# A change to a kernel

A Trainium2 kernel in raw Bass. Each change is traced through the code before it is run; then its result is given, and at the end why.

## The inputs

From the reference program:

~~~python
kernel_name = 'mk_gnn_resnorm_d2_gnn_r64_9df5e3'
~~~

The reference program's inputs, by name, type and shape:

~~~text
x: float32 [100000, 64]
src: int32 [25000]
dst: int32 [25000]
edge_attr_16: float32 [25000, 16]
edge_attr_3: float32 [25000, 3]
L0_gnn_W: float32 [64, 256]
L0_gnn_W_edge: float32 [16, 256]
L0_gnn_att_src: float32 [4, 64]
L0_gnn_att_dst: float32 [4, 64]
L0_gnn_att_edge: float32 [4, 64]
L0_gnn_bias: float32 [256]
L0_gnn_Wp: float32 [256, 64]
L0_gnn_bp: float32 [64]
L0_gnn_gamma: float32 [64]
L0_gnn_beta: float32 [64]
L1_gnn_Wd1: float32 [3, 64]
L1_gnn_bd1: float32 [64]
L1_gnn_g1: float32 [64]
L1_gnn_b1: float32 [64]
L1_gnn_Wd2: float32 [64, 64]
L1_gnn_bd2: float32 [64]
L1_gnn_g2: float32 [64]
L1_gnn_b2: float32 [64]
L1_gnn_W1: float32 [64, 64]
L1_gnn_W2: float32 [64, 64]
L1_gnn_W3: float32 [64, 64]
~~~

## The kernel

This version passes the check below. Parts that the changes do not touch are left out, as marked.

~~~python
import concourse.bass as bass
from concourse import mybir
from contextlib import ExitStack
N, E, F, H = 100000, 25000, 64, 4
EPS = 1e-5
BIG = 1.0e30
SKIP = 8388608.0
COLS = 512
NODES = 2 * COLS
DENSE = -(-N // NODES)
UNITS = 50
TILES = 4 * UNITS
EP = UNITS * COLS
QR = TILES // 2
PAIRS = UNITS // 2
# ... lines 16 to 22 left out
for _n, _w in (("WT", H * 128), ("Wp", H * 128), ("WeT", H * 16), ("aS", H), ("aD", H), ("aE", H), ("bias", H)):
# ... lines 24 to 28 left out
for _n, _w in (("bp", 1), ("gamma", 1), ("beta", 1), ("g1", 1), ("b1", 1), ("bd2", 1), ("g2", 1), ("b2", 1),
               ("Wd1T", 7), ("Wd2T", 128), ("Wqq", 128), ("Wv", 128), ("ident", 128), ("C", 128),
               ("ind", 2), ("dA", 128), ("dB", 128), ("head", H * 128)):
# ... lines 32 to 34 left out
class Unit:
    def __init__(self, i, off):
        self.i, self.off = i, off
    def back(self, n):
        return Unit(self.i, self.off - n)
    def count(self, n=1):
        return self.i * 4 + (self.off + n)
    def halves(self, n=0):
        return self.i * 2 + (self.off // 2 + n)
# ... lines 44 to 49 left out
    def valid(self, n):
        return not self.static() or 0 <= self.count(0) < n
class EdgeUnit:
    def __init__(self, i, off):
        self.i, self.off = i, off
    def count(self, n=1):
        return self.i * 2 + (self.off + n)
    def halves(self, n=0):
        return self.i + (self.off // 2 + n)
    def next(self):
        return EdgeUnit(self.i, self.off + 1)
    def valid(self, n):
        return not isinstance(self.i, int) or 0 <= self.count(0) < n
def atleast(eng, sem, value):
    if not isinstance(value, int) or value > 0:
        eng.wait_ge(sem, value)
# ... lines 66 to 87 left out
def slots(eng, total, skew, body, ahead=0):
# ... lines 89 to 96 left out
def gnn(nc, x, gidx, drow, dblk, eaT, ea3, p64, p128, out):
    x1 = nc.dram_tensor("x1_table", [N, F], fp32, kind="Internal").ap()
    logit_rows = nc.dram_tensor("logit_rows", [CH, EP], fp32, kind="Internal").ap()
    weight_rows = nc.dram_tensor("weight_rows", [24, EP], bf16, kind="Internal").ap()
    mask_rows = nc.dram_tensor("mask_rows", [3, EP], bf16, kind="Internal").ap()
    target_rows = nc.dram_tensor("target_rows", [128, TILES * F], fp32, kind="Internal").ap()
    with ExitStack() as ctx:
        def sb(name, shape, dt=fp32):
            return ctx.enter_context(nc.sbuf_tensor(name, shape, dt))
        def sem(name):
            return ctx.enter_context(nc.semaphore(name))
        def places(ph, phase):
            def buffer(name, shape, dt=fp32):
                return ph.enter_context(nc.sbuf_tensor(f"{phase}_{name}", shape, dt))
            def semaphore(name):
                return ph.enter_context(nc.semaphore(f"{phase}_{name}"))
            return buffer, semaphore
        bank = [ctx.enter_context(nc.psum_tensor(f"bank{i}", [128, COLS], fp32)) for i in range(8)]
        prm64 = sb("prm64", [64, W64])
        prm = sb("prm", [128, W128])
        gix = sb("gix", [128, UNITS * 8], i32)
        XT = sb("XT", [128, EP])
        def c64(n):
            return prm64[:, P64[n][0]:P64[n][1]]
        def c128(n):
            return prm[:, P128[n][0]:P128[n][1]]
        ident, Cm = c128("ident"), c128("C")
        Mstack = sb("Mstack", [128, H, F])
        Mblk = sb("Mblk", [128, 128])
        Wal = sb("Wal", [128, CH])
        WalE = sb("WalE", [16, CH])
        c0 = sb("c0", [128, 1])
        c0x = sb("c0x", [128, 1])
        ncbeta = sb("ncbeta", [128, 1])
        CG = sb("CG", [128, 128])
        Wd1 = sb("Wd1", [7, 128])
        b2row = sb("b2row", [1, 128])
        b2part = sb("b2part", [1, 128], bf16)
        b2rest = sb("b2rest", [1, 128])
# ... lines 136 to 142 stand in the diff
            "params_loaded", "products_made", "products_copied", "beta_projected", "zeroed", "indices_loaded"))
        with nc.Block() as block:
            @block.sync
# ... lines 146 to 151 left out
            def _(pe):
                pe.wait_ge(s_prm, 32)
                WT, Wp, WeT = (c64(n).rearrange("c (h k) -> c h k", h=H) for n in ("WT", "Wp", "WeT"))
                for h in range(H):
                    nc.tensor.matmul(bank[0][:, h * F:(h + 1) * F], WT[:, h, :], Wp[:, h, 0:F],
                                     start=True, stop=True)
                    nc.tensor.matmul(bank[1][:, 0:F], WT[:, h, :], Wp[:, h, 0:F], start=(h == 0), stop=(h == H - 1))
                for h in range(H):
                    nc.tensor.matmul(bank[2][:, h:h + 1], WT[:, h, :], c64("aS")[:, h:h + 1], start=True, stop=True)
                    nc.tensor.matmul(bank[2][:, 4 + h:5 + h], WT[:, h, :], c64("aD")[:, h:h + 1], start=True, stop=True)
                    nc.tensor.matmul(bank[3][0:16, h:h + 1], WeT[:, h, :], c64("aE")[:, h:h + 1], start=True, stop=True)
                for h in range(H):
                    nc.tensor.matmul(bank[4][:, 0:1], Wp[:, h, :], c64("bias")[:, h:h + 1],
                                     start=(h == 0), stop=(h == H - 1))
                nc.tensor.matmul(bank[5][:, 0:1], Cm, c128("beta"), start=True, stop=True)
                nc.tensor.matmul(bank[0][0:1, 256:384], c128("bd2"), Cm, start=True, stop=True)
                nc.tensor.matmul(bank[6][0:7, 0:128], c128("Wd1T"), Cm, start=True, stop=True)
                nc.tensor.matmul(bank[7][:, 0:128], c128("Wd2T"), Cm, start=True, stop=True).then_inc(s_pe0, 1)
                pe.wait_ge(s_ev0, 2)
                nc.tensor.matmul(bank[5][:, 3:4], Mblk[:, :], c128("beta"), start=True, stop=True).then_inc(s_pe1, 1)
            @block.vector
            def _(dve):
                nc.vector.memset(Mblk[:, :], 0.0)
                nc.vector.memset(b2parts[:, :, :], 0.0)
                nc.vector.memset(Wal[:, :], 0.0)
# ... lines 177 to 183 stand in the diff
                nc.vector.tensor_copy(Mblk[64:128, 64:128], bank[1][64:128, 0:F])
                nc.vector.tensor_copy(Wal[0:64, 0:4], bank[2][0:64, 0:4])
                nc.vector.tensor_copy(Wal[64:128, 0:4], bank[2][64:128, 4:8])
                nc.vector.tensor_copy(Wal[64:128, 8:12], bank[2][64:128, 0:4]).then_inc(s_ev0, 1)
                dve.wait_ge(s_ev0, 1)
                nc.vector.tensor_tensor(Wal[64:128, 8:12], Wal[64:128, 8:12], bank[2][64:128, 4:8], ALU.add)
                nc.vector.tensor_copy(WalE[:, 0:4], bank[3][0:16, 0:4])
                nc.vector.tensor_copy(WalE[:, 4:8], bank[3][0:16, 0:4])
                nc.vector.tensor_tensor(c0[:, :], bank[4][:, 0:1], c128("bp"), ALU.add)
                nc.vector.tensor_scalar(ncbeta[:, :], bank[5][:, 0:1], -1.0, None, ALU.mult)
                nc.vector.tensor_scalar(minus[:, :], ident, -1.0, None, ALU.mult)
                nc.vector.tensor_scalar(CG[:, :], Cm, c128("gamma"), None, ALU.mult)
                nc.vector.memset(ones[:, :], 1.0)
                nc.vector.tensor_copy(Wd1[:, :], bank[6][0:7, 0:128])
                nc.vector.tensor_copy(Wd2[:, :], bank[7][:, 0:128])
                nc.vector.tensor_scalar(c128("Wqq")[0:64, :], c128("Wqq")[0:64, :], -1.0, None, ALU.mult).then_inc(s_ev0, 1)
                for k in range(3):
                    src = b2row if k % 2 == 0 else b2rest
                    if k == 0:
                        nc.vector.tensor_copy(b2row[:, :], bank[0][0:1, 256:384]).then_inc(s_b2, 1)
                        dve.wait_ge(s_b2, 1)
                    spread = src[:, :].unsqueeze(1).to_broadcast([1, 4, 128])
                    nc.vector.tensor_copy(b2parts[32 * k:32 * k + 1, :, :], spread)
# ... lines 207 to 214 left out
                nc.vector.tensor_tensor(c0x[:, :], c0[:, :], bank[5][:, 3:4], ALU.subtract)
        with ExitStack() as ph:
# ... lines 217 to 236 left out
            pT, pH, pR, pA = bank[0], bank[1], bank[2], bank[3]
            pG, pX, pP = [bank[4], bank[5]], bank[6], bank[7]
# ... lines 239 to 250 left out
            def node_rows(table, u):
# ... lines 252 to 254 left out
                else:
                    t = table[bass.ds(u.count(0) * NODES, NODES), :]
# ... lines 257 to 259 left out
            def _(sp):
# ... lines 261 to 263 left out
                def store(u):
# ... lines 265 to 270 left out
                def load_attributes(e):
                    atleast(sp, l_made, e.count(-1))
                    sp.dma_start(eab[e.off % 2][:, :], eaT[:, bass.ds(e.count(0) * COLS, COLS)])\
                        .then_inc(ea_loaded[e.off % 2], 16)
                def store_logits(e):
                    sp.wait_ge(l_copied, e.count(1))
                    sp.dma_start(logit_rows[:, bass.ds(e.count(0) * COLS, COLS)], lrow[e.off % 2][:, :])\
                        .then_inc(l_stored[e.off % 2], 16)
                def slot(u):
# ... lines 280 to 289 left out
                    if u.back(5).valid(DENSE):
                        store(u.back(5))
                slots(sp, DENSE, 6, slot, ahead=4)
# ... lines 293 to 296 left out
            def _(pool):
                def stage_sources(e):
                    if e.valid(UNITS):
                        atleast(pool, gathered[e.off % 2], e.halves(0) * 128)
                        nc.gpsimd.tensor_copy(stage[e.off % 2][:, 0:4], gix[:, bass.ds(e.count(0) * 8, 4)])\
                            .then_inc(sources_staged, 1)
                def stage_targets(e):
                    nc.gpsimd.tensor_copy(stage[e.off % 2][:, 4:8], gix[:, bass.ds(e.count(0) * 8 + 4, 4)])\
                        .then_inc(targets_staged, 1)
                def gather(e, js):
                    a = e.off % 2
                    for j in js:
                        pool.indirect_dma_start(
                            out=pairs[a][:, j % 4, F * (j // 4):F * (j // 4) + F], out_offset=None, in_=x,
                            in_offset=bass.IndirectOffsetOnAxis(ap=stage[a][:, j:j + 1], axis=0))\
# ... lines 312 to 320 left out
                def slot(u):
# ... lines 322 to 327 left out
            def _(pe):
# ... lines 329 to 339 left out
                def centre(u):
                    pe.wait_ge(h_made, u.count(1))
                    atleast(pe, sq_made, u.count(0))
                    nc.tensor.matmul(pH[:, :], Cm, hb[u.off % 2][:, :], start=True, stop=True).then_inc(hc_made, 1)
                def variance(u):
# ... lines 345 to 351 left out
                def to_rows(u):
                    b = u.off % 2
                    atleast(pe, scaled, u.count(-1))
                    for j in range(4):
                        c = slice(j * 128, (j + 1) * 128)
                        nc.tensor.matmul(pG[b][:, c], hc[b][:, c], CG[:, :], start=True, stop=True)
# ... lines 358 to 363 left out
                def turn_pairs(e):
                    a = e.off % 2
                    pe.wait_ge(gathered[a], e.halves(1) * 128)
# ... lines 367 to 370 left out
                def logits(e):
                    a = e.off % 2
                    pe.wait_ge(pair_copied, e.count(1))
                    pe.wait_ge(ea_loaded[a], e.halves(1) * 16)
# ... lines 375 to 377 left out
                def slot(u):
# ... lines 379 to 395 left out
            def _(act):
                def copy_x(u):
                    act.wait_ge(xt_made, u.count(1))
                    atleast(act, g_rows_made, u.count(-3))
                    nc.scalar.activation(xT[u.off % 4][:, :], pT[:, :], ACT.Identity, bias=c128("beta")).then_inc(x_copied, 1)
                def elu_parts(u):
                    b = u.off % 2
                    act.wait_ge(p_made, u.count(1))
                    atleast(act, g_made, u.count(-1))
                    nc.scalar.activation(ex[b][:, :], pP[:, :], ACT.Exp, bias=c0x[:, :])
                    nc.scalar.activation(rl[b][:, :], pP[:, :], ACT.Relu, bias=c0x[:, :]).then_inc(e_made, 1)
                def square(u):
                    b = u.off % 2
                    act.wait_ge(hc_made, u.count(1))
                    atleast(act, g_rows_made, u.count(-1))
                    nc.scalar.activation(sq[b][:, :], pH[:, :], ACT.Square, bias=ncbeta[:, :])
                    nc.scalar.activation(hc[b][:, :], pH[:, :], ACT.Identity, bias=ncbeta[:, :]).then_inc(sq_made, 1)
                def square_y(u):
                    b = u.off % 2
                    act.wait_ge(y_made, u.count(1))
                    atleast(act, y_summed, u.count(-1))
                    nc.scalar.activation(q2[b][:, :, :], yc[u.off % 4][:, :, :], ACT.Square, scale=F ** -0.5).then_inc(y_squared, 1)
                def copy_pairs(e):
                    act.wait_ge(pair_turned, e.count(1))
                    nc.scalar.activation(XT[:, bass.ds(e.count(0) * COLS, COLS)], pA[:, :], ACT.Copy).then_inc(pair_copied, 1)
# ... lines 421 to 425 left out
                def slot(u):
# ... lines 427 to 440 left out
            def _(dve):
                def elu(u):
                    b = u.off % 2
                    dve.wait_ge(e_made, u.count(1))
                    atleast(dve, h_made, u.count(0))
                    nc.vector.scalar_tensor_tensor(gb[:, :], ex[b][:, :], 1.0, rl[b][:, :], ALU.min, ALU.add).then_inc(g_made, 1)
                def residual(u):
                    b = u.off % 2
                    atleast(dve, hc_made, u.count(-1))
                    dve.wait_ge(g_made, u.count(1))
                    nc.vector.tensor_tensor(hb[b][:, :], gb[:, :], xT[u.off % 4][:, :], ALU.add).then_inc(h_made, 1)
                def add_eps(u):
                    dve.wait_ge(var_made, u.count(1))
                    atleast(dve, roots_made, u.count(0))
                    nc.vector.tensor_scalar(v[:, 0:8], pR[:, 0:8], EPS, None, ALU.add).then_inc(v1_made, 1)
                def root(u, k):
# ... lines 457 to 464 left out
                def scale(u):
                    b = u.off % 2
                    dve.wait_ge(roots_made, u.count(1))
                    dve.wait_ge(g_rows_made, u.count(1))
                    atleast(dve, y_made, u.count(0))
                    nc.vector.tensor_tensor(yb[:, :, :], pG[b][:, :].rearrange("p (r f) -> p r f", f=F),
                                            w[:, 0:8].unsqueeze(2).to_broadcast([128, 8, F]), ALU.mult).then_inc(scaled, 1)
                def add_scaled(u):
                    dve.wait_ge(scaled, u.count(1))
                    atleast(dve, out_made, u.count(-3))
                    nc.vector.tensor_tensor(yc[u.off % 4][:, :, :], yb[:, :, :], pX[:, :].rearrange("p (r f) -> p r f", f=F),
                                            ALU.add).then_inc(y_made, 1)
                def sum_squares(u):
                    b = u.off % 2
                    dve.wait_ge(y_squared, u.count(1))
                    atleast(dve, v2_made, u.count(0))
                    nc.vector.tensor_reduce(s2[:, :], q2[b][:, :, :], AX.X, ALU.add).then_inc(y_summed, 1)
# ... lines 482 to 497 left out
                def slot(u):
# ... lines 499 to 501 left out
                    has_roots = u.back(2).valid(DENSE + 2)
# ... lines 503 to 535 left out
        with ExitStack() as ph:
# ... lines 537 to 587 left out
            def _(pe):
                for n, (c0_, c1_, forward, maxima) in enumerate(ROUNDS):
                    groups = [(c0_, maxima), (maxima, c1_)] if maxima else [(c0_, c1_)]
                    pe.wait_ge(ends_made, n + 1)
                    for g, (a, b) in enumerate(groups):
                        for k in range(2):
                            for h in range(2):
                                last = nc.tensor.transpose(bank[2 * g + k][0:b - a, h * QR:(h + 1) * QR],
# ... lines 596 to 598 left out
                    for g, (a, b) in enumerate(groups):
                        for h in range(2):
                            first = h * QR + (0 if forward else 1)
                            last = nc.tensor.transpose(bank[4 + h][0:QR, a:b], chain[0:b - a, g, first:first + QR],
# ... lines 603 to 610 left out
            def _(dve):
# ... lines 612 to 616 left out
                def spread(t, n):
                    return t.unsqueeze(2).to_broadcast([QR, 2, n, 128])
# ... lines 619 to 631 left out
                def segment_scan(n, out_, from_):
# ... lines 633 to 643 left out
                    for g, (a, b) in enumerate(groups):
                        for k in range(2):
                            last = nc.vector.tensor_copy(rowT[0:b - a, g, k, :], bank[2 * g + k][0:b - a, 0:2 * QR])
# ... lines 647 to 663 left out
                    for h in range(2):
                        last = nc.vector.tensor_copy(carry[:, h, c0_:c1_], bank[4 + h][0:QR, c0_:c1_])
# ... lines 666 to 692 left out
                step(nc.vector.tensor_tensor(pre[:, :, :, :], pre[:, :, :, :], spread(lasts[:, :, :], 9), ALU.mult))
                segment_scan(1, tot, pre)
                step(nc.vector.reciprocal(tot[:, :, 8, :], tot[:, :, 8, :]))
                step(nc.vector.tensor_tensor(loop[:, :, :, :], tot[:, :, 4:8, :], spread(tot[:, :, 8, :], 4), ALU.mult))
# ... lines 697 to 704 left out
                step(nc.vector.tensor_tensor(pre[:, :, 0:4, :], pre[:, :, 0:4, :], spread(lasts[:, :, :], 4), ALU.mult))
# ... lines 706 to 710 left out
                step(nc.vector.tensor_tensor(weight[:, :, 4:8, :], peak[:, :, :, :], spread(lasts[:, :, :], 4), ALU.mult))
                step(nc.vector.tensor_copy(part[:, 0, :, :, :], weight[:, :, :, :]))
                step(nc.vector.tensor_tensor(rest[:, :, :, :], weight[:, :, :, :], part[:, 0, :, :, :], ALU.subtract))
                step(nc.vector.tensor_copy(part[:, 1, :, :, :], rest[:, :, :, :]))
                step(nc.vector.tensor_tensor(weight[:, :, :, :], rest[:, :, :, :], part[:, 1, :, :, :], ALU.subtract))
# ... lines 716 to 722 stand in the diff
            start = sbp("start", [128, 1])
            xd = [sbp(f"xd{i}", [128, COLS]) for i in range(4)]
            ex, rl, gb, hb, sq, hc = (sbp(n, [128, COLS]) for n in ("ex", "rl", "gb", "hb", "sq", "hc"))
            yb, q2 = sbp("yb", [128, 8, F]), sbp("q2", [128, 8, F])
            yc = [sbp(f"yc{i}", [128, 8, F]) for i in range(2)]
            xr = [sbp(f"xr{i}", [128, 8, F]) for i in range(2)]
            s2 = sbp("s2", [128, 8])
# ... lines 730 to 736 stand in the diff
            stored = [semp(f"stored{i}") for i in range(2)]
            (spread_made, z_made, z_used, halfway, crossed, summed, xd_copied,
             e_made, g_made, h_made, hc_made, sq_made, var_made, rows_made, v1_made, roots_made, root_steps, scaled,
             yc_made, squared, s_made, v2_made, xr_made, a_staged, b_staged, cleared, flagged) = (semp(n) for n in (
                 "spread_made", "z_made", "z_used", "halfway", "crossed", "summed",
# ... lines 742 to 745 left out
            def columns(u, s):
                return bass.ds(u.count(0) * (-2 * COLS) + ((PAIRS - 1) * 2 * COLS + s * COLS), COLS)
            @block.sync
            def _(sp):
# ... lines 750 to 758 stand in the diff
                    b = u.off % 2
                    sp.wait_ge(xr_made, u.count(1))
                    for s in range(2):
                        at = bass.ds(u.count(0) * (-8 * F) + ((PAIRS - 1) * 8 * F + s * 4 * F), 4 * F)
                        sp.dma_start(target_rows[:, at].rearrange("p (j f) -> p j f", f=F),
                                     xr[b][:, :, :].rearrange("p (j s) f -> p s j f", s=2)[:, s, :, :]).then_inc(stored[b], 16)
                def slot(u):
                    if u.static() and u.count(0) == 0:
                        load(u)
                    if u.back(-1).valid(PAIRS):
                        load(u.back(-1))
                    if u.back(4).valid(PAIRS):
                        store(u.back(4))
                slots(sp, PAIRS, 5, slot)
                for b in range(2):
                    sp.wait_ge(stored[b], 32 * ((PAIRS + 1 - b) // 2))
            @block.gpsimd
            def _(pool):
                def stage_part(u, s, staged):
                    if not u.valid(PAIRS):
                        return
                    atleast(pool, scattered[u.off % 2], u.halves(0) * 128)
                    nc.gpsimd.tensor_copy(stage[u.off % 2][:, 4 * s:4 * s + 4],
                                          first_rows[:, bass.ds(u.count(0) * -8 + ((PAIRS - 1) * 8 + 4 * s), 4)]).then_inc(staged, 1)
                def scatter(u, s):
                    b = u.off % 2
                    for j in range(4):
                        pool.indirect_dma_start(
                            out=x1, out_offset=bass.IndirectOffsetOnAxis(ap=stage[b][:, 4 * s + j:4 * s + j + 1], axis=0),
                            in_=xr[b][:, 2 * j + s, :], in_offset=None, bounds_check=last_row, oob_is_err=False)\
                            .then_inc(scattered[b], 16)
                last_row = pool.alloc_register("last_row")
                pool.reg_mov(last_row, N - 1)
                def slot(u):
                    if u.static() and u.count(0) == 0:
                        stage_part(u, 0, a_staged)
                    u = u.back(4)
                    if not u.valid(PAIRS):
                        return
                    pool.wait_ge(xr_made, u.count(1))
                    pool.wait_ge(a_staged, u.count(1))
                    stage_part(u, 1, b_staged)
                    scatter(u, 0)
                    pool.wait_ge(b_staged, u.count(1))
                    stage_part(u.back(-1), 0, a_staged)
                    scatter(u, 1)
                slots(pool, PAIRS, 5, slot)
                for b in range(2):
# ... lines 807 to 828 stand in the diff
                    nc.tensor.matmul(pH[:, :], Cm, hb[:, :], start=True, stop=True).then_inc(hc_made, 1)
                def variance(u):
                    pe.wait_ge(sq_made, u.count(1))
                    atleast(pe, v1_made, u.count(0))
                    for j in range(4):
                        last = nc.tensor.matmul(pR[:, 2 * j:2 * j + 2], sq[:, j * 128:(j + 1) * 128], c128("ind"),
                                                start=True, stop=True)
                    last.then_inc(var_made, 1)
                def to_rows(u, j):
                    if j == 0:
                        atleast(pe, yc_made, u.count(0))
                    c = slice(j * 128, (j + 1) * 128)
# ... lines 841 to 855 stand in the diff
                def copy_targets(u):
                    atleast(act, rows_made, u.count(-3) * 4)
                    nc.scalar.activation(xd[u.off % 4][0:64, :], XT[64:128, columns(u, 0)], ACT.Identity,
                                         bias=c128("beta")[64:128, :])
                    nc.scalar.activation(xd[u.off % 4][64:128, :], XT[64:128, columns(u, 1)], ACT.Identity,
                                         bias=c128("beta")[64:128, :]).then_inc(xd_copied, 1)
                def elu_parts(u):
                    b = u.off % 2
                    act.wait_ge(summed, u.count(1))
                    atleast(act, g_made, u.count(0))
                    nc.scalar.activation(ex[:, :], ys[b][:, :], ACT.Exp, bias=c0[:, :])
                    nc.scalar.activation(rl[:, :], ys[b][:, :], ACT.Relu, bias=c0[:, :]).then_inc(e_made, 1)
                def square(u):
                    act.wait_ge(hc_made, u.count(1))
                    atleast(act, rows_made, u.count(0) * 4)
                    nc.scalar.activation(sq[:, :], pH[:, :], ACT.Square, bias=ncbeta[:, :])
                    nc.scalar.activation(hc[:, :], pH[:, :], ACT.Identity, bias=ncbeta[:, :]).then_inc(sq_made, 1)
                def square_y(u):
                    act.wait_ge(yc_made, u.count(1))
# ... lines 875 to 902 stand in the diff
                    dve.wait_ge(halfway if s else summed, u.count(1))
                    nc.vector.tensor_copy(start[64 - 64 * s:128 - 64 * s, :], ys[b][64 * s:64 * s + 64, 0:1])\
                        .then_inc(crossed, 1)
                def elu(u):
                    dve.wait_ge(e_made, u.count(1))
                    atleast(dve, h_made, u.count(0))
                    nc.vector.scalar_tensor_tensor(gb[:, :], ex[:, :], 1.0, rl[:, :], ALU.min, ALU.add).then_inc(g_made, 1)
                def residual(u):
                    atleast(dve, hc_made, u.count(0))
                    dve.wait_ge(g_made, u.count(1))
                    dve.wait_ge(xd_copied, u.count(1))
                    nc.vector.tensor_tensor(hb[:, :], gb[:, :], xd[u.off % 4][:, :], ALU.add).then_inc(h_made, 1)
                def add_eps(u):
                    dve.wait_ge(var_made, u.count(1))
                    atleast(dve, roots_made, u.count(0))
                    nc.vector.tensor_scalar(v[:, 0:8], pR[:, 0:8], EPS, None, ALU.add).then_inc(v1_made, 1)
                def sum_squares(u):
# ... lines 920 to 925 left out
                def root(u, k):
# ... lines 927 to 934 left out
                def scale(u):
                    dve.wait_ge(roots_made, u.count(1))
                    dve.wait_ge(rows_made, u.count(1) * 4)
                    atleast(dve, yc_made, u.count(0))
                    nc.vector.tensor_tensor(yb[:, :, :], pG[:, :].rearrange("p (r f) -> p r f", f=F),
                                            w[:, 0:8].unsqueeze(2).to_broadcast([128, 8, F]), ALU.mult).then_inc(scaled, 1)
                def add_scaled(u):
                    dve.wait_ge(scaled, u.count(1))
                    atleast(dve, xr_made, u.count(-1))
                    nc.vector.tensor_tensor(yc[u.off % 2][:, :, :], yb[:, :, :], pC[:, :].rearrange("p (r f) -> p r f", f=F),
                                            ALU.add).then_inc(yc_made, 1)
                def finish(u):
                    b = u.off % 2
                    dve.wait_ge(flagged, u.count(1))
                    atleast(dve, scattered[b], u.halves(0) * 128)
                    atleast(dve, stored[b], u.halves(0) * 32)
                    nc.vector.tensor_tensor(xr[b][:, :, :], yc[b][:, :, :],
                                            wf[:, :].unsqueeze(2).to_broadcast([128, 8, F]), ALU.mult).then_inc(xr_made, 1)
                def flag(u):
                    dve.wait_ge(roots_made, u.count(2))
                    atleast(dve, xr_made, u.count(0))
                    at = bass.ds(u.count(0) * -8 + (PAIRS - 1) * 8, 8)
                    nc.vector.tensor_tensor(wf[:, :].rearrange("p (j s) -> p s j", s=2),
                                            w[:, 8:16].rearrange("p (j s) -> p s j", s=2),
                                            firsts[:, at].rearrange("p (s j) -> p s j", s=2), ALU.mult).then_inc(flagged, 1)
                def slot(u):
                    if u.static() and u.count(0) == 0:
                        nc.vector.memset(v[:, :], 1.0)
                        nc.vector.memset(start[:, :], 0.0).then_inc(cleared, 1)
                        dve.wait_ge(cleared, 1)
                    has_roots = u.back(2).valid(PAIRS + 1)
# ... lines 966 to 1000 stand in the diff
            with ExitStack() as ph:
                sbp, semp = places(ph, "dist")
                ea = [sbp(f"ea{i}", [7, COLS]) for i in range(2)]
# ... lines 1004 to 1008 left out
                pL, pT = [[bank[0], bank[1]], [bank[2], bank[3]]], [bank[4], bank[5]]
# ... lines 1010 to 1015 left out
                def _(sp):
                    def slot(u):
# ... lines 1018 to 1020 left out
                        sp.dma_start(ea[u.off % 2][:, :], ea3[:, bass.ds(u.count(0) * COLS, COLS)])\
                            .then_inc(ea_in[u.off % 2], 16)
                    slots(sp, PAIRS, 3, slot)
                @block.tensor
                def _(pe):
                    def first(u):
                        b = u.off % 2
                        pe.wait_ge(ea_in[b], u.halves(1) * 16)
# ... lines 1029 to 1051 left out
                    def slot(u):
# ... lines 1053 to 1060 left out
                    slots(pe, PAIRS, 3, slot)
                @block.scalar
                def _(act):
                    def square(n, u):
                        act.wait_ge(lin[n], u.count(1))
                        atleast(act, smd[n], u.count(0))
                        nc.scalar.activation(sq[n][:, :, :], pL[n][u.off % 2][:, :].rearrange("p (r f) -> p r f", f=F),
                                             ACT.Square, scale=F ** -0.5).then_inc(sqd[n], 1)
                    def gelu(n, u):
                        act.wait_ge(tnd[n], u.count(1))
                        if n == 0:
                            atleast(act, lin[1], u.count(0))
                            nc.scalar.activation(d1[:, :], pT[0][:, :], ACT.Gelu, bias=c128("b1"), scale=c128("g1"))\
                                .then_inc(gld[0], 1)
                        else:
                            nc.scalar.activation(D[:, bass.ds(u.count(0) * COLS, COLS)], pT[1][:, :], ACT.Gelu,
                                                 bias=c128("b2"), scale=c128("g2")).then_inc(gld[1], 1)
                    def slot(u):
                        if u.valid(PAIRS):
                            square(0, u)
                        if u.back(2).valid(PAIRS):
                            square(1, u.back(2))
# ... lines 1083 to 1086 left out
                    slots(act, PAIRS, 3, slot)
                @block.vector
                def _(dve):
                    def sum_squares(n, u):
                        dve.wait_ge(sqd[n], u.count(1))
                        atleast(dve, vmd[n], u.count(0))
                        nc.vector.tensor_reduce(s2[n][:, :], sq[n][:, :, :], AX.X, ALU.add).then_inc(smd[n], 1)
                    def add_eps(n, u):
                        dve.wait_ge(smd[n], u.count(1))
                        atleast(dve, roots_made, u.count(2 * n))
                        nc.vector.tensor_scalar(v[:, 8 * n:8 * n + 8], s2[n][:, :], EPS, None, ALU.add).then_inc(vmd[n], 1)
                    def root(u, k):
# ... lines 1099 to 1112 left out
                    def slot(u):
# ... lines 1114 to 1116 left out
                        for k in range(1, ROOT_STEPS + 1):
                            if u.back(1).valid(PAIRS + 2):
                                root(u.back(1), k)
# ... lines 1120 to 1123 left out
                        if u.valid(PAIRS):
                            sum_squares(0, u)
                        if u.back(2).valid(PAIRS):
                            sum_squares(1, u.back(2))
                        if u.valid(PAIRS):
                            add_eps(0, u)
# ... lines 1130 to 1132 left out
            with ExitStack() as ph:
# ... lines 1134 to 1136 left out
                mask = [sbp(f"mask{i}", [128, COLS], bf16) for i in range(2)]
# ... lines 1138 to 1143 left out
                sums = [sbp(f"sums{i}", [128, COLS]) for i in range(2)]
# ... lines 1145 to 1164 left out
                def _(sp):
                    def slot(u):
# ... lines 1167 to 1180 left out
                def _(pool):
# ... lines 1182 to 1207 left out
                    def slot(u):
# ... lines 1209 to 1227 left out
                def _(pe):
                    def turn(u):
                        pe.wait_ge(gathered[u.off % 2], u.halves(1) * 64)
                        pe.wait_ge(targets_in[u.off % 2], u.halves(1) * 16)
# ... lines 1232 to 1247 left out
                    def falls(u):
# ... lines 1249 to 1251 left out
                        pe.wait_ge(mask_in[b], u.halves(1) * 32)
# ... lines 1253 to 1256 left out
                    def turn_sums(u):
                        b = u.off % 2
                        pe.wait_ge(summed, u.count(1))
# ... lines 1260 to 1266 left out
                    def slot(u):
# ... lines 1268 to 1277 left out
                def _(act):
# ... lines 1279 to 1290 left out
                    def square(u):
                        act.wait_ge(cen_made, u.count(1))
                        atleast(act, s2_made, u.count(0))
                        nc.scalar.activation(sqr[:, :, :], cen[u.off % 2][:, :, :], ACT.Square, scale=F ** -0.5).then_inc(sqr_made, 1)
                    def slot(u):
# ... lines 1296 to 1303 left out
                def _(dve):
                    def hold(u):
                        b = u.off % 2
                        dve.wait_ge(turned, u.count(1))
                        dve.wait_ge(mask_in[b], u.halves(1) * 32)
# ... lines 1309 to 1312 left out
                    def maxima(u):
# ... lines 1314 to 1316 left out
                        dve.wait_ge(mask_in[b], u.halves(1) * 32)
# ... lines 1318 to 1332 left out
                    def scan_sums(u):
# ... lines 1334 to 1337 left out
                        nc.vector.tensor_tensor_scan(sums[b][:, :], decay[b][:, :], term[b][:, :],
                                                     sums[1 - b][:, COLS - 1:COLS], ALU.mult, ALU.add).then_inc(summed, 1)
# ... lines 1340 to 1349 left out
                    def residual(u):
                        dve.wait_ge(quo_made, u.count(1))
                        atleast(dve, cen_made, u.count(0))
                        nc.vector.tensor_tensor(res[:, :, :], quo[:, :, :],
                                                pD[:, :].rearrange("p (j g) -> p j g", j=4)[:, :, F:2 * F], ALU.add)\
                            .then_inc(res_made, 1)
# ... lines 1356 to 1361 left out
                    def centre(u):
                        dve.wait_ge(nmean_made, u.count(1))
                        atleast(dve, out_made, u.count(-1))
                        nc.vector.tensor_tensor(cen[u.off % 2][:, :, :], res[:, :, :],
                                                nmean[:, :].unsqueeze(2).to_broadcast([128, 4, F]), ALU.add).then_inc(cen_made, 1)
                    def sum_squares(u):
                        dve.wait_ge(sqr_made, u.count(1))
                        nc.vector.tensor_reduce(s2[:, :], sqr[:, :, :], AX.X, ALU.add).then_inc(s2_made, 1)
                    def add_eps(u):
                        dve.wait_ge(s2_made, u.count(1))
                        nc.vector.tensor_scalar(v[:, :], s2[:, :], EPS, None, ALU.add).then_inc(v_made, 1)
                    def root(u, k):
                        if u.valid(UNITS):
                            if k == 1:
                                dve.wait_ge(v_made, u.count(1))
                            root_step(nc, dve, k, v[:, :], w[:, :], ta[:, :], tb[:, :], root_steps, u.count(0), roots_made)
                    def scale(u):
                        b = u.off % 2
                        dve.wait_ge(roots_made, u.count(1))
                        atleast(dve, scattered[b], u.halves(0) * 64)
                        nc.vector.tensor_tensor(orow[b][:, :, :], cen[b][:, :, :], w[:, :].unsqueeze(2).to_broadcast([128, 4, F]),
                                                ALU.mult).then_inc(out_made, 1)
                    def slot(u):
                        if u.static() and u.count(0) == 0:
                            nc.vector.memset(xe[1][64:128, COLS - 1:COLS], 0.0)
                            nc.vector.memset(top[1][:, COLS:COLS + 1], -BIG)
                            nc.vector.memset(sums[1][:, COLS - 1:COLS], 0.0).then_inc(cleared, 1)
# ... lines 1389 to 1425 left out
def _layout(a):
# ... lines 1427 to 1439 left out
    before, after = np.concatenate([edge, d[:-1]]), np.concatenate([d[1:], edge])
# ... lines 1441 to 1466 left out
    head = np.zeros((128, H * 128), np.float32)
# ... lines 1468 to 1495 left out
~~~

## The check

Each version is built for the chip and then run in the instruction-level simulator with its race detector on. The run must end, and the outputs must be finite and agree with the reference within bounds. A version can fail by a data race, a semaphore race, a deadlock, NaN or inf, wrong values, a read of memory that it has not written, or a refusal by the build. The simulator fills memory that was never written with NaN and refuses most reads of bytes that still belong to an earlier tile.

## Change 1, to the kernel above

~~~diff
--- before.py
+++ after.py
@@ -136,7 +136,7 @@
         b2parts = sb("b2parts", [96, 4, 128], bf16)
         ones = sb("ones", [96, 128], bf16)
         Wd2 = sb("Wd2", [128, 128])
-        headsel = sb("headsel", [24, H, 128], bf16)
+        headsel = sb("headsel", [56, H, 128], bf16)
         minus = sb("minus", [128, 128])
         s_b2 = sem("bias_split")
         s_prm, s_pe0, s_ev0, s_pe1, s_z0, s_gix = (sem(n) for n in (
@@ -177,7 +177,9 @@
                 nc.vector.memset(WalE[:, :], 0.0).then_inc(s_z0, 1)
                 dve.wait_ge(s_z0, 1)
                 dve.wait_ge(s_prm, 32)
-                nc.vector.tensor_copy(headsel[:, :, :], c128("head")[0:24, :].rearrange("r (h m) -> r h m", h=H))
+                for s in range(2):
+                    nc.vector.tensor_copy(headsel[32 * s:32 * s + 24, :, :],
+                                          c128("head")[0:24, :].rearrange("r (h m) -> r h m", h=H))
                 dve.wait_ge(s_pe0, 1)
                 nc.vector.tensor_copy(Mstack[:, :, :], bank[0][:, 0:H * F].rearrange("p (h f) -> p h f", h=H))
                 nc.vector.tensor_copy(Mblk[0:64, 0:64], bank[1][0:64, 0:F])
@@ -716,7 +718,7 @@
                 nc.vector.tensor_copy(part[:, 2, :, :, :], weight[:, :, :, :]).then_inc(weights_done, 1)
         with ExitStack() as ph:
             sbp, semp = places(ph, "first")
-            wt = [sbp(f"wt{i}", [24, 2 * COLS], bf16) for i in range(2)]
+            wt = [sbp(f"wt{i}", [56, COLS], bf16) for i in range(2)]
             mask = [sbp(f"mask{i}", [128, COLS], bf16) for i in range(2)]
             zb = [sbp(f"zb{i}", [128, COLS]) for i in range(4)]
             ys = [sbp(f"ys{i}", [128, COLS]) for i in range(2)]
@@ -730,7 +732,7 @@
             v, w, ta, tb = (sbp(n, [128, 16]) for n in ("v", "w", "ta", "tb"))
             wf = sbp("wf", [128, 8])
             stage = [sbp(f"stage{i}", [128, 8], i32) for i in range(2)]
-            pB, pY, pH, pR, pG = [bank[0], bank[1]], bank[2], bank[4], bank[5], bank[6]
+            pB, pY, pH, pR, pG = [bank[0], bank[1]], [bank[2], bank[3]], bank[4], bank[5], bank[6]
             pC = bank[7]
             w_loaded = [semp(f"w_loaded{i}") for i in range(2)]
             scattered = [semp(f"scattered{i}") for i in range(2)]
@@ -750,9 +752,8 @@
                 def load(u):
                     b = u.off % 2
                     atleast(sp, summed, u.count(-1))
-                    sp.dma_start(wt[b][:, :], weight_rows[:, bass.ds(u.count(0) * (-2 * COLS) + (PAIRS - 1) * 2 * COLS, 2 * COLS)])\
-                        .then_inc(w_loaded[b], 16)
                     for s in range(2):
+                        sp.dma_start(wt[b][32 * s:32 * s + 24, :], weight_rows[:, columns(u, s)]).then_inc(w_loaded[b], 16)
                         sp.dma_start(mask[b][64 * s:64 * s + 64, :],
                                      mask_rows[2:3, columns(u, s)].to_broadcast([64, COLS])).then_inc(w_loaded[b], 16)
                 def store(u):
@@ -807,22 +808,20 @@
                     pool.wait_ge(scattered[b], 128 * ((PAIRS + 1 - b) // 2))
             @block.tensor
             def _(pe):
-                def sums(u, n):
-                    b = u.off % 2
+                def spread(u, n):
+                    b, s, h = u.off % 2, 1 - n % 2, n // 2
                     if n == 0:
-                        pe.wait_ge(w_loaded[b], u.halves(1) * 48)
-                    if n < 2 * H:
-                        s, h = 1 - n // H, n % H
-                        atleast(pe, z_made, u.count(0) * (2 * H) + (n - 1))
-                        nc.tensor.matmul(pB[n % 2][:, :], headsel[:, h, :], wt[b][:, s * COLS:(s + 1) * COLS],
-                                         start=True, stop=True).then_inc(spread_made, 1)
-                    if n > 1:
-                        s, h = 1 - (n - 2) // H, (n - 2) % H
-                        if h == 0:
-                            atleast(pe, halfway if s else summed, u.count(0))
-                        pe.wait_ge(z_made, u.count(0) * (2 * H) + (n - 1))
-                        nc.tensor.matmul(pY[64 * s:64 * s + 64, :], Mstack[:, h, :], zb[(n - 2) % 4][:, :],
-                                         start=(h == 0), stop=(h == H - 1)).then_inc(z_used, 1)
+                        pe.wait_ge(w_loaded[b], u.halves(1) * 64)
+                    atleast(pe, z_made, u.count(0) * (2 * H) + (n - 1))
+                    nc.tensor.matmul(pB[n % 2][:, :], headsel[32 * s:32 * s + 24, h, :], wt[b][32 * s:32 * s + 24, :],
+                                     start=True, stop=True).then_inc(spread_made, 1)
+                def head_sum(u, n):
+                    b, s, h = u.off % 2, 1 - n % 2, n // 2
+                    if h == 0:
+                        atleast(pe, halfway if s else summed, u.count(-1))
+                    pe.wait_ge(z_made, u.count(0) * (2 * H) + (n + 1))
+                    nc.tensor.matmul(pY[b][64 * s:64 * s + 64, :], Mstack[:, h, :], zb[n % 4][:, :],
+                                     start=(h == 0), stop=(h == H - 1)).then_inc(z_used, 1)
                 def centre(u):
                     pe.wait_ge(h_made, u.count(1))
                     atleast(pe, sq_made, u.count(0))
@@ -841,15 +840,20 @@
                     nc.tensor.matmul(pG[:, c], hc[:, c], CG[:, :], start=True, stop=True)
                     nc.tensor.matmul(pC[:, c], xd[u.off % 4][:, c], Cm, start=True, stop=True).then_inc(rows_made, 1)
                 def slot(u):
-                    for n in range(2 * H + 2):
-                        if u.valid(PAIRS):
-                            sums(u, n)
-                        if n == 0 and u.back(2).valid(PAIRS):
+                    if u.back(2).valid(PAIRS):
+                        centre(u.back(2))
+                    for h in range(H + 1):
+                        if u.valid(PAIRS) and h < H:
+                            spread(u, 2 * h)
+                            spread(u, 2 * h + 1)
+                        if h == 2 and u.back(2).valid(PAIRS):
                             variance(u.back(2))
-                        if 1 <= n <= 4 and u.back(2).valid(PAIRS):
-                            to_rows(u.back(2), n - 1)
-                        if n == 5 and u.back(1).valid(PAIRS):
-                            centre(u.back(1))
+                        if u.valid(PAIRS) and h > 0:
+                            head_sum(u, 2 * h - 2)
+                            head_sum(u, 2 * h - 1)
+                        if h > 2 and u.back(2).valid(PAIRS):
+                            to_rows(u.back(2), 2 * h - 6)
+                            to_rows(u.back(2), 2 * h - 5)
                 slots(pe, PAIRS, 5, slot)
             @block.scalar
             def _(act):
@@ -875,28 +879,27 @@
                     atleast(act, s_made, u.count(0))
                     nc.scalar.activation(q2[:, :, :], yc[u.off % 2][:, :, :], ACT.Square, scale=F ** -0.5).then_inc(squared, 1)
                 def slot(u):
-                    if u.back(1).valid(PAIRS):
-                        elu_parts(u.back(1))
                     if u.back(3).valid(PAIRS):
                         square_y(u.back(3))
-                    if u.valid(PAIRS):
-                        copy_targets(u)
+                    if u.back(2).valid(PAIRS):
+                        square(u.back(2))
                     if u.back(1).valid(PAIRS):
-                        square(u.back(1))
+                        copy_targets(u.back(1))
+                        elu_parts(u.back(1))
                 slots(act, PAIRS, 5, slot)
             @block.vector
             def _(dve):
                 def product(u, n):
                     dve.wait_ge(spread_made, u.count(0) * (2 * H) + (n + 1))
                     atleast(dve, z_used, u.count(0) * (2 * H) + (n - 3))
-                    nc.vector.tensor_tensor(zb[n % 4][:, :], pB[n % 2][:, :], XT[:, columns(u, 1 - n // H)], ALU.mult)\
+                    nc.vector.tensor_tensor(zb[n % 4][:, :], pB[n % 2][:, :], XT[:, columns(u, 1 - n % 2)], ALU.mult)\
                         .then_inc(z_made, 1)
                 def scan(u, s):
                     b, half = u.off % 2, slice(64 * s, 64 * s + 64)
-                    dve.wait_ge(z_used, u.count(0) * (2 * H) + (2 - s) * H)
+                    dve.wait_ge(z_used, u.count(1) * (2 * H))
                     atleast(dve, e_made, u.count(-1))
                     atleast(dve, crossed, u.count(0) * 2 + (1 - s))
-                    nc.vector.tensor_tensor_scan(ys[b][half, ::-1], mask[b][half, ::-1], pY[half, ::-1], start[half, :],
+                    nc.vector.tensor_tensor_scan(ys[b][half, ::-1], mask[b][half, ::-1], pY[b][half, ::-1], start[half, :],
                                                  ALU.mult, ALU.add).then_inc(halfway if s else summed, 1)
                 def cross(u, s):
                     b = u.off % 2
@@ -966,35 +969,33 @@
                     for n in range(2 * H):
                         if u.valid(PAIRS):
                             product(u, n)
-                        if n == 1 and u.back(1).valid(PAIRS):
-                            elu(u.back(1))
-                        if n == 2 and u.back(1).valid(PAIRS):
-                            residual(u.back(1))
-                        if n == 3:
-                            if u.back(3).valid(PAIRS):
-                                sum_squares(u.back(3))
+                        if n in (1, 3) and u.back(1).valid(PAIRS):
+                            scan(u.back(1), 1 if n == 1 else 0)
+                            cross(u.back(1), 1 if n == 1 else 0)
+                        if n == 3 and u.back(3).valid(PAIRS):
+                            sum_squares(u.back(3))
+                        if n == 5:
+                            if u.back(4).valid(PAIRS):
+                                finish(u.back(4))
                             if u.back(2).valid(PAIRS):
                                 add_eps(u.back(2))
-                        if n == 4 and u.valid(PAIRS):
-                            scan(u, 1)
-                        if n == 5 and u.back(4).valid(PAIRS):
-                            finish(u.back(4))
-                        if n >= 4 and has_roots:
-                            root(u.back(2), 2 * n - 7)
-                        if n == 4 and u.valid(PAIRS):
-                            cross(u, 1)
-                        if n >= 4 and has_roots:
-                            root(u.back(2), 2 * n - 6)
+                        if n >= 5 and has_roots:
+                            root(u.back(2), 2 * n - 9)
+                            root(u.back(2), 2 * n - 8)
+                    if u.back(1).valid(PAIRS):
+                        elu(u.back(1))
+                    if has_roots:
+                        root(u.back(2), 7)
+                    if u.back(1).valid(PAIRS):
+                        residual(u.back(1))
+                    if has_roots:
+                        root(u.back(2), 8)
                     if u.back(2).valid(PAIRS):
                         scale(u.back(2))
                     if u.back(3).valid(PAIRS):
                         flag(u.back(3))
-                    if u.valid(PAIRS):
-                        scan(u, 0)
                     if u.back(2).valid(PAIRS):
                         add_scaled(u.back(2))
-                    if u.valid(PAIRS):
-                        cross(u, 0)
                 slots(dve, PAIRS, 5, slot)
         with ExitStack() as dist:
             D = XT[:, 0:PAIRS * COLS]
~~~

### Trace

1. The hunks in order.
- `headsel` goes from 24 to 56 rows, and a second copy of `head` goes to rows 32..55.
- `wt` goes from `[24, 2*COLS]` to `[56, COLS]`, with half s at rows 32s..32s+23.
- `pY` becomes `[bank[2], bank[3]]`.
- `load` issues four DMAs per unit instead of three, all on `w_loaded[b]`.
- PE: `sums` splits into `spread` and `head_sum`, n now alternates s, the waits on `w_loaded`, `halfway`, `summed` and `z_made` change, and the slot is reordered.
- ACT: `square` moves to u-2 and `copy_targets` to u-1.
- DVE: `product` columns follow n % 2, `scan` waits for all eight head sums, scan and cross move to u-1, and the roots are respread.

2. Operands of the new spread. For s=1 it reads `headsel[32:56, h, :]` and `wt[b][32:56, :]`. Both have K=24, start at partition 32 and are bf16. Every row read is written: `headsel` by the two copies, `wt` by `sp.dma_start(wt[b][32 * s:32 * s + 24, :], weight_rows[:, columns(u, s)])`. Rows 24..31 are written by nobody and read by nobody in the printed lines. Each copy is a one-input DVE copy starting at partition 0 or 32. SBUF use shrinks, since `wt` per partition halves from 2048 to 1024 bytes.

3. Row tiles. The Trainium skill's PSUM page says TensorE writes from different row tiles must not hit one bank at once. n even gives s=1, row tile 32, bank 0. n odd gives s=0, row tile 0, bank 1. Each spread bank sees one row tile only. Head sums use K=128 into banks 2 and 3, and centre, variance and rows use banks 4 to 7. No bank is shared between row tiles.

4. Do the two accumulation groups interleaved in `pY[b]` clear each other? n=0 starts on partitions 64..127 and n=1 starts on 0..63, before n=2 accumulates. The PSUM page gives the zero region as bank × written quadrants, so s=1 covers quadrants 2 and 3 and s=0 covers 0 and 1. They are disjoint, so the flags `start=(h == 0)` stay right.

5. Load counts. There are four DMAs of 16 per unit, hence 64. Unit 0: b=0, halves(1)=1, wait 64. Unit 1: b=1, 64. Unit 2: b=0, 128. `load(u)` waits `summed >= u-1`, meaning scan(u-2, 0) is done. That scan waited `z_used >= (u-1)*8`, so all spreads and head sums of u-2 are finished with `wt[b]`, and the mask reads of both halves are over because scan 0 follows `cross(.,1)` waiting on `halfway`. The same wait keeps two units off one semaphore.

6. Spread/product/head-sum ring, unit u, base 8u. PE order: sp0 sp1 sp2 sp3 hs0 hs1 sp4 sp5 variance hs2 hs3 sp6 sp7 hs4 hs5 hs6 hs7, with `to_rows` 0,1 after hs5 and 2,3 after hs7.
- sp2 waits z_made 8u+1 (product 0), and sp3 waits 8u+2.
- hs0 waits 8u+1 and reads `zb[0]`.
- product 4 needs spread_made 8u+5 and z_used 8u+1, which is hs0.
- product 5 needs z_used 8u+2, which is hs1.
- sp7 waits 8u+6, product 5, which needs sp5 and hs1, both earlier.
- product 7 needs z_used 8u+4: hs3 precedes sp7.

At the boundary, sp0 of u+1 waits 8u+7 (product 6, bank 0) and sp1 waits 8u+8. No cycle appears, and no bank or `zb` slot is overwritten early.

7. Meaning of n. `spread` and `head_sum` both use s = 1 - n%2, h = n//2, and `columns(u, 1 - n % 2)` in `product` agrees. The four heads of each half sum into `pY[b][64s:...]`, so values match.

8. Is `pY[b]` reused safely? hs0 of u waits `halfway >= u-1`, meaning scan(u-2,1) is complete. hs1 waits `summed >= u-1`. The last users of that bank are scans of u-2, while scan(u-1) reads the other bank. Scan(u-1) waits `z_used >= 8u`, so PE no longer writes its bank.

9. Scan chain. In slot u, n=1 does scan(u-1,1) then cross, and n=3 does scan(u-1,0) then cross. scan(u,1) waits `crossed >= 2u`; scan(u,0) waits 2u+1. `start[0:64]` is rewritten by cross(u,1) only after cross(u-1,0) waited on `summed`. `ys[b]` is guarded by `e_made >= u-1`, which is elu_parts(u-2). The n loop runs even when u is invalid, so slot PAIRS=25 still scans unit 24.

10. Could the new slots deadlock? Take slot u=10.
- PE starts with centre(8), needing `h_made` 9: residual(8), DVE slot 9.
- ACT: square_y(7) needs `yc_made` 8, add_scaled(7), DVE slot 9. square(8) needs hc_made 9 (just made) and rows_made 32, to_rows(7), PE slot 9. copy_targets(9) needs rows_made 24. elu_parts(9) needs summed 10, DVE slot 10 at n=3.
- DVE: sum_squares(7) needs square_y(7), first in the ACT slot. add_eps(8) at n=5 needs variance(8), issued after sp5 and before anything needing product 6. finish(6) needs flag(6), DVE slot 9.
- elu(9) needs elu_parts(9). residual(9) needs hc_made 9. scale(8) needs rows_made 36, and to_rows(8) needs products 4..7 and yc_made 8. flag(7) needs roots_made 9 and xr_made 7. add_scaled(8) needs xr_made 7, finish(6).
- SP load(11) waits summed 10, reached at n=3, and store(6) follows. Unit 10's weights were issued in SP slot 9 on summed 9, from DVE slot 9.

Every wait points backwards.

11. Single buffers. `pH`: centre(8) waits sq_made 8. `hb`: residual(9) waits hc_made 9, so centre(8) has read it. `sq` and `hc`: square(8) waits rows_made 32, after to_rows(7). `pR`: variance waits v1_made 8. `pG` and `pC`: to_rows j=0 waits yc_made 8. `xd[9%4]` was last read by to_rows(5), and rows_made 24 covers it.

12. Roots. Before, n=4..7 issued k = 1..8. Now n=5..7 issue 1..6, with 7 and 8 after. The same eight come in order, behind sum_squares and add_eps. The body of `root` is left out, but both v writes still precede k=1. flag(7) reads w after roots_made 9, and finish(7) waits `flagged` before the next k=1. In slot 27 root(25) runs with sum_squares(24) ahead, and flag(24) waits roots_made 26, consistent with `valid(PAIRS + 1)`.

13. Weighing. No fault was found in operands, counts, banks or order. Unseen uses of `headsel` outside this phase cannot be judged. The riskiest new access is the interleaved accumulation in `pY[b]`, closed by the disjoint quadrants of `pY[b][64 * s:64 * s + 64, :]` and by the `halfway`/`summed` wait at `u.count(-1)`. The forecast is a pass.

Verdict before the run: it passes the check (chance of passing: 86 in 100).

### Result

The version passed the check. It also gave the right result on a Trainium2 chip.

## Why change 1 passed

A near version deadlocked:

~~~text
DeadlockException: Deadlock detected!
simulate(): machine quiescent with 46 timeline(s) still parked — deadlock:
  core 0 I-2587: parked on SemWait { wait: SyncWait { sync_type: semaphore, id: 168, ant_name: Some("first_summed"), wait_mode: sem_ge_imm, wait_value: Some(5), wait_reg: None }, receive_overhead_ns: 0 }
  core 0 I-2806: parked on SemWait { wait: SyncWait { sync_type: semaphore, id: 185, ant_name: Some("first_xr_made"), wait_mode: sem_ge_imm, wait_value: Some(1), wait_reg: None }, receive_overhead_ns: 8 }
[cut]
~~~

From that version to this one (the hunks that bear on the fault; 4 others are left out):

~~~diff
--- before.py
+++ after.py
@@ -847,12 +847,13 @@
                             spread(u, 2 * h)
                             spread(u, 2 * h + 1)
-                        if h == 1 and u.back(3).valid(PAIRS):
-                            variance(u.back(3))
+                        if h == 2 and u.back(2).valid(PAIRS):
+                            variance(u.back(2))
                         if u.valid(PAIRS) and h > 0:
                             head_sum(u, 2 * h - 2)
                             head_sum(u, 2 * h - 1)
-                        if h > 0 and u.back(3).valid(PAIRS):
-                            to_rows(u.back(3), h - 1)
-                slots(pe, PAIRS, 6, slot)
+                        if h > 2 and u.back(2).valid(PAIRS):
+                            to_rows(u.back(2), 2 * h - 6)
+                            to_rows(u.back(2), 2 * h - 5)
+                slots(pe, PAIRS, 5, slot)
             @block.scalar
             def _(act):
@@ -879,12 +880,12 @@
                     nc.scalar.activation(q2[:, :, :], yc[u.off % 2][:, :, :], ACT.Square, scale=F ** -0.5).then_inc(squared, 1)
                 def slot(u):
+                    if u.back(3).valid(PAIRS):
+                        square_y(u.back(3))
                     if u.back(2).valid(PAIRS):
                         square(u.back(2))
-                    if u.back(4).valid(PAIRS):
-                        square_y(u.back(4))
                     if u.back(1).valid(PAIRS):
                         copy_targets(u.back(1))
                         elu_parts(u.back(1))
-                slots(act, PAIRS, 6, slot)
+                slots(act, PAIRS, 5, slot)
             @block.vector
             def _(dve):
@@ -972,25 +973,29 @@
                             scan(u.back(1), 1 if n == 1 else 0)
                             cross(u.back(1), 1 if n == 1 else 0)
-                        if n == 3:
+                        if n == 3 and u.back(3).valid(PAIRS):
+                            sum_squares(u.back(3))
+                        if n == 5:
                             if u.back(4).valid(PAIRS):
-                                sum_squares(u.back(4))
-                            if u.back(3).valid(PAIRS):
-                                add_eps(u.back(3))
-                        if n == 5 and u.back(5).valid(PAIRS):
-                            finish(u.back(5))
-                        if n >= 4 and has_roots:
-                            root(u.back(3), 2 * n - 7)
-                            root(u.back(3), 2 * n - 6)
+                                finish(u.back(4))
+                            if u.back(2).valid(PAIRS):
+                                add_eps(u.back(2))
+                        if n >= 5 and has_roots:
+                            root(u.back(2), 2 * n - 9)
+                            root(u.back(2), 2 * n - 8)
                     if u.back(1).valid(PAIRS):
                         elu(u.back(1))
-                    if u.back(3).valid(PAIRS):
-                        scale(u.back(3))
-                    if u.back(4).valid(PAIRS):
-                        flag(u.back(4))
+                    if has_roots:
+                        root(u.back(2), 7)
                     if u.back(1).valid(PAIRS):
                         residual(u.back(1))
+                    if has_roots:
+                        root(u.back(2), 8)
+                    if u.back(2).valid(PAIRS):
+                        scale(u.back(2))
                     if u.back(3).valid(PAIRS):
-                        add_scaled(u.back(3))
-                slots(dve, PAIRS, 6, slot)
+                        flag(u.back(3))
+                    if u.back(2).valid(PAIRS):
+                        add_scaled(u.back(2))
+                slots(dve, PAIRS, 5, slot)
         with ExitStack() as dist:
             D = XT[:, 0:PAIRS * COLS]
~~~

The code decides this: each engine's queue is in order, so a wait placed early holds back everything behind it. The easiest break is DVE's `sum_squares` at n = 3, before products 4 to 7. It needs `square_y` from ACT in the same slot.

Here ACT issues `square_y(u.back(3))` first, and its `yc_made` comes from the previous slot. `square(u.back(2))` follows, and its `rows_made` need is also met one slot earlier, because `to_rows` runs on `u.back(2)`.

In the near version ACT issued `square(u.back(2))` before `square_y(u.back(4))`, while PE ran `to_rows(u.back(3), h - 1)`. In slot 4, `square(2)` waits `rows_made` 8, so for `to_rows(1, 3)` at h = 4. PE reaches that only after products 4 to 7. DVE stands at `sum_squares(0)`, waiting for `square_y(0)` behind `square(2)`. The cycle is closed.

The message fits. `scan(3, 0)` left `summed` at 4, so the parked `first_summed` wait for 5 is likely SP's `load(6)`. The wait on `first_xr_made` for 1 is likely Pool before `scatter(0)`, since `finish(0)` lies in slot 5. The message names no engine.

The trace in hindsight. The forecast was right. Step 10 decided it: it noted `square_y(7)` "first in the ACT slot", placed `to_rows(7)` in PE slot 9, and put `add_eps(8)` after a variance issued behind sp5. The first two placements are what the near version lacked; its `variance` at h == 1 already came before anything that `add_eps` at n = 3 holds back.



Step 12 rested partly on the left-out body of `root`. The passing run settles that doubt and the unseen uses of `headsel` for the simulator. The chip run gave the right result with the interleaved groups in `pY[b]`, in line with step 4's quadrant rule.

To carry over. When a software pipeline across in-order engine queues is reskewed, check each wait placed mid-slot: follow its producer through everything queued ahead of it on that engine, and see whether any of that needs work the waiting engine issues later in the same slot.
